# A change to a kernel

A Trainium2 kernel in raw Bass. Each change is traced through the code before it is run; then its result is given, and at the end why.

## The inputs

The reference program's inputs, by name, type and shape:

~~~text
L0_attn_y_all: float32 [2, 2048, 256]
L0_attn_Wq: float32 [256, 256]
L0_attn_bq: float32 [256]
L0_attn_Wk: float32 [256, 256]
L0_attn_bk: float32 [256]
L0_attn_Wv: float32 [256, 256]
L0_attn_bv: float32 [256]
L0_attn_Wo: float32 [256, 256]
L0_attn_bo: float32 [256]
L0_ffn_W_r: float32 [256, 256]
L0_ffn_W_k: float32 [256, 256]
L0_ffn_W_v: float32 [256, 256]
L0_ffn_mu_r: float32 [256]
L0_ffn_mu_k: float32 [256]
~~~

## The kernel

This version passes the check below. Parts that the changes do not touch are left out, as marked.

~~~python
import concourse.bass as bass
from concourse import mybir
from contextlib import ExitStack
def attention_channel_mix_block(nc, y, wq, bq, wk, bk, wv, bv, wo, bo, w_r, w_k, w_v, mu_r, mu_k, out):
    f32, f32r = mybir.dt.float32, mybir.dt.float32r
    ALU, ACT = mybir.AluOpType, mybir.ActivationFunctionType
    B, T, C = y.shape
    P = 128
    KC = C // P
    TG = 4
    GW = TG * P
    GB = T // GW
# ... lines 13 to 18 stand in the diff
    def width(G, c, p):
        return (p + 1) * P if c == G % GB else GW
    y_t = y.rearrange("b (n p) c -> p (b n) c", p=P)
    out_t = out.rearrange("b (n p) c -> p (b n) c", p=P)
    ctx = ExitStack()
    with ctx:
        def sb(name, shape, dt=f32):
            return ctx.enter_context(nc.sbuf_tensor(name, shape, dt))
        def sem(name):
            return ctx.enter_context(nc.semaphore(name))
        x_in = sb("x_in", [P, 2, TG, C])
        xhat = sb("xhat", [P, TG, C])
# ... lines 31 to 37 stand in the diff
        e_row = sb("e_row", [P, T])
        DIAG = [P * (p * (p + 1) // 2) for p in range(TG + 1)]
        e_diag = sb("e_diag", [P, DIAG[TG]])
        e_col = sb("e_col", [P, TG])
        prob = sb("prob", [P, 2, GW])
        pT_hi, pT_lo = sb("pT_hi", [P, 2, GW], f32r), sb("pT_lo", [P, 2, GW], f32r)
        hT = sb("hT", [P, 2, KC, GW + 1])
# ... lines 45 to 50 stand in the diff
        ffn_hi, ffn_lo = sb("ffn_hi", [P, 3, KC, C], f32r), sb("ffn_lo", [P, 3, KC, C], f32r)
        cols = sb("cols", [P, 8, KC])
        BQ, BK, BV, MU_R, MU_K, OM_R, OM_K = range(7)
# ... lines 54 to 56 left out
        b_out = sb("b_out", [P, C])
        ident = sb("ident", [P, P])
        minus_half = sb("minus_half", [P, TG])
        stats = sb("stats", [P, TG, 6])
        mean_var = sb("mean_var", [P, TG, 2])
        var_eps = sb("var_eps", [P, TG])
        rstd = sb("rstd", [P, TG])
        stats2 = sb("stats2", [P, TG, 6])
        mean_var2 = sb("mean_var2", [P, TG, 2])
        var_eps2 = sb("var_eps2", [P, TG])
        rstd2 = sb("rstd2", [P, TG])
        row_max = sb("row_max", [P, 2, TG])
        neg_max = sb("neg_max", [P, TG])
        alpha = sb("alpha", [P, TG])
        row_sum = sb("row_sum", [P, TG])
        part_sum = sb("part_sum", [P, TG])
        inv_sum = sb("inv_sum", [P, TG])
        raw_k, raw_q = h_out[:, 0:2, :], h_out[:, 2:4, :]
        raw_v, raw_o = x1[:, 0:2, :], x1[:, 2:4, :]
        raw_ffn = mix[:, 0:3, :].rearrange("p m (k c) -> p m k c", k=KC)
# ... lines 77 to 101 stand in the diff
        def store(sp, G):
            for i in range(2):
                sp.wait_ge(out_ready, 2 * G + i + 1)
                t = G * TG + 2 * i
                sp.dma_start(out_t[:, t:t + 2, :], h_out[:, 2 * i:2 * i + 2, :]).then_inc(stored, 16)
        @block.sync
        def _(sp):
# ... lines 109 to 123 left out
            store(sp, NG - 1)
            sp.wait_ge(stored, 32 * NG)
        @block.gpsimd
        def _(pool):
            g = nc.gpsimd
            g.memset(ident[:], 0.0).then_inc(const_ready, 1)
            g.memset(minus_half[:], -0.5).then_inc(const_ready, 1)
# ... lines 131 to 148 stand in the diff
                    pool.wait_ge(ff_used, 2 * G + i + 1)
                    s = slice(2 * i, 2 * i + 2)
                    g.tensor_tensor(h_out[:, s, :], h_out[:, s, :], x1[:, s, :], ALU.add).then_inc(out_ready, 1)
            for G in range(NG):
                pool.wait_ge(e_copied, G + 1)
                e0 = (G % GB) * GW
                for p in range(TG):
                    w = (p + 1) * P
                    g.affine_select(out=e_diag[:, DIAG[p]:DIAG[p] + w], in_=e_row[:, e0:e0 + w],
                                    compare_op=ALU.is_ge, fill=MASKED, base=p * P,
                                    pattern=[[-1, w]], channel_multiplier=1).then_inc(mask_ready, 1)
# ... lines 160 to 178 stand in the diff
            a = nc.scalar
            with nc.allow_non_contiguous_dma(reason="vectors of 256 numbers, once"):
                for i, vec in enumerate((bq, bk, bv, mu_r, mu_k)):
                    sc.dma_start(cols[:, i, :], vec.rearrange("(k p) -> p k", p=P)).then_inc(col_loaded, 16)
            for i, (dst, src) in enumerate(((wkT, bank_g[0]), (wqT, bank_g[1]), (wvT, bank_s[0]))):
                sc.wait_ge(fold_ready, i + 1)
                a.activation(dst, src[:].rearrange("p (k c) -> p k c", k=KC), ACT.Copy).then_inc(fold_moved, 1)
            def high(dst, src, done, **kw):
                a.activation(dst, src, ACT.Copy, **kw).then_inc(done, 1)
# ... lines 188 to 190 left out
            def kT_part(G, h):
                sc.wait_ge(kT_ready, KC * G + h + 1)
                if G == 0 and h == 0:
                    sc.wait_ge(fold_split, 3)
                g0 = (G % GB) * GW
                a.activation(kT_hi[:, h, g0:g0 + GW], bank_s[h][:], ACT.Identity, bias=bkq[:, h:h + 1]).then_inc(kT_high, 1)
            def v_part(G, t):
                sc.wait_ge(v_ready, TG * G + t + 1)
                high(v_hi[:, (G % GB) * TG + t, :], (bank_p + bank_o)[t][:, 0:C], v_high)
# ... lines 200 to 206 stand in the diff
            high(wkq_hi[:], bank_s[1][:].rearrange("p (k c) -> p k c", k=KC), fold_moved, scale=SCALE)
            sc.wait_ge(fold_ready, 5)
            for h in range(KC):
                high(wvo_hi[:, h, 0:C], (bank_o[0], bank_o[1])[h][:, 0:C], fold_moved)
            sc.wait_ge(fold_ready, 6)
            high(wvo_hi[:, :, C:C + 1], bank_p[0][:, 0:KC].rearrange("p (k a) -> p k a", a=1), fold_moved, scale=SCALE)
            for h in range(KC):
                kT_part(0, h)
# ... lines 215 to 251 stand in the diff
                def mu_part(j):
                    h, mu = j % KC, (MU_K, MU_R)[j // KC]
                    sc.wait_ge(hT_copied, KC * G + h + 1)
                    high(mix[:, j], hT[:, G % 2, h, 1:GW + 1], mu_done, scale=cols[:, mu, h:h + 1])
                def mix_part(j):
                    sc.wait_ge(mixed, 2 * KC * G + j + 1)
                    high(mix_hi[:, j], mix[:, j], mix_high)
# ... lines 259 to 311 stand in the diff
            def kT_part(G, h):
                dve.wait_ge(kT_high, KC * G + h + 1)
                g0 = (G % GB) * GW
                v.scalar_tensor_tensor(kT_lo[:, h, g0:g0 + GW], bank_s[h][:], bkq[:, h:h + 1],
                                       kT_hi[:, h, g0:g0 + GW].bitcast(f32), ALU.add, ALU.subtract).then_inc(kT_split, 1)
            def v_part(G, t):
                dve.wait_ge(v_high, TG * G + t + 1)
                bank, tile = (bank_p + bank_o)[t], (G % GB) * TG + t
                last = v.tensor_scalar(e_col[:, t:t + 1], bank[:, C:C + 1], e_const[:, 0:1], None, ALU.add)
# ... lines 321 to 331 stand in the diff
            for h in range(KC):
                xT_part(0, h)
            dve.wait_ge(fold_moved, 4)
            v.scalar_tensor_tensor(wkq_lo[:], bank_s[1][:].rearrange("p (k c) -> p k c", k=KC), SCALE,
                                   wkq_hi[:].bitcast(f32), ALU.mult, ALU.subtract).then_inc(fold_split, 1)
            dve.wait_ge(fold_moved, 6)
            for h in range(KC):
                last = v.tensor_tensor(wvo_lo[:, h, 0:C], bank_o[h][:, 0:C], wvo_hi[:, h, 0:C].bitcast(f32), ALU.subtract)
            dve.wait_ge(fold_moved, 7)
            v.scalar_tensor_tensor(wvo_lo[:, :, C:C + 1], bank_p[0][:, 0:KC].rearrange("p (k a) -> p k a", a=1), SCALE,
                                   wvo_hi[:, :, C:C + 1].bitcast(f32), ALU.mult, ALU.subtract).then_inc(fold_split, 1)
            v.tensor_scalar(e_const[:], bank_p[0][:, 2 * KC:2 * KC + 1], SCALE, None, ALU.mult)
            v.tensor_scalar(bkq[:], bank_p[0][:, KC:2 * KC], SCALE, None, ALU.mult).then_inc(fold_split, 1)
            dve.wait_ge(fold_ready, 7)
            v.tensor_tensor(b_out[:], bank_p[1][:, 0:C], bo_rows, ALU.add).then_inc(bias_ready, 1)
            for h in range(KC):
# ... lines 348 to 436 stand in the diff
                    v.scalar_tensor_tensor(mix[:, j], hT[:, G % 2, h, 0:GW], cols[:, om, h:h + 1], mix[:, j],
                                           ALU.mult, ALU.add).then_inc(mixed, 1)
# ... lines 439 to 455 stand in the diff
            mm = nc.tensor.matmul
            def product(dst, parts):
                last = None
                for n, (a_hi, a_lo, b_hi, b_lo) in enumerate(parts):
                    end = n == len(parts) - 1
                    mm(dst, a_hi, b_hi, start=n == 0, stop=False)
                    mm(dst, a_hi, b_lo, start=False, stop=False)
                    last = mm(dst, a_lo, b_hi, start=False, stop=end)
                return last
# ... lines 465 to 471 stand in the diff
                    for t in range(TG):
                        last = nc.tensor.transpose(bank_g[h][:, t * P:(t + 1) * P], xhat[:, t, h * P:(h + 1) * P], ident[:])
                    last.then_inc(xT_ready, 1)
            def kT(G):
                pe.wait_ge(xT_split, KC * (G + 1))
                for h in range(KC):
                    project(bank_s[h][:], wkq_hi, wkq_lo, slice(h * P, (h + 1) * P), xT_hi, xT_lo).then_inc(kT_ready, 1)
            def vv(G):
                if G > 0:
                    pe.wait_ge(o_added, FIRST[G])
                for t in range(TG):
                    rows = slice(t * P, (t + 1) * P)
                    product((bank_p + bank_o)[t][:, 0:C + 2],
                            [(xT_hi[:, k, rows], xT_lo[:, k, rows], wvo_hi[:, k, :], wvo_lo[:, k, :]) for k in range(KC)])\
# ... lines 486 to 530 stand in the diff
                for d in range(KC):
                    for k in range(KC):
                        last = nc.tensor.transpose(bank[:, d * C + k * P:d * C + (k + 1) * P], raw[:, k, d * P:(d + 1) * P], ident[:])
                last.then_inc(fold_ready, 1)
            pe.wait_ge(fold_moved, 3)
            xT(0)
            for h in range(KC):
                for d in range(KC):
                    last = mm(bank_s[1][:, h * C:(h + 1) * C], wkT[:, d, h * P:(h + 1) * P], wqT[:, d, :], start=d == 0, stop=d == KC - 1)
# ... lines 540 to 550 left out
            for d in range(KC):
                last = mm(bank_p[0][:, 2 * KC:2 * KC + 1], cols[:, BK, d:d + 1].to_broadcast([P, P]), cols[:, BQ, d:d + 1],
                          start=d == 0, stop=d == KC - 1)
            last.then_inc(fold_ready, 1)
            for d in range(KC):
                last = mm(bank_p[1][:, 0:C], cols[:, BV, d:d + 1].to_broadcast([P, P]), raw_o[:, d, :], start=d == 0, stop=d == KC - 1)
            last.then_inc(fold_ready, 1)
            pe.wait_ge(fold_split, 1)
            kT(0)
            pe.wait_ge(fold_split, 3)
# ... lines 561 to 570 stand in the diff
                                                   raw_ffn[:, i, d, k * P:(k + 1) * P], ident[:])
# ... lines 572 to 622 stand in the diff
_INS = ["L0_attn_y_all", "L0_attn_Wq", "L0_attn_bq", "L0_attn_Wk", "L0_attn_bk", "L0_attn_Wv", "L0_attn_bv", "L0_attn_Wo",
        "L0_attn_bo", "L0_ffn_W_r", "L0_ffn_W_k", "L0_ffn_W_v", "L0_ffn_mu_r", "L0_ffn_mu_k"]
def kernel(**inputs):
# ... lines 626 to 640 left out
~~~

## The check

Each version is built for the chip and then run in the instruction-level simulator with its race detector on. The run must end, and the outputs must be finite and agree with the reference within bounds. A version can fail by a data race, a semaphore race, a deadlock, NaN or inf, wrong values, a read of memory that it has not written, or a refusal by the build. The simulator fills memory that was never written with NaN and refuses most reads of bytes that still belong to an earlier tile.

## Change 1, to the kernel above

~~~diff
--- before.py
+++ after.py
@@ -13,6 +13,7 @@
     NG = B * GB
     SCALE = float(C) ** -0.5
     MASKED = -3.0e38
+    FFN_SCALE = (1.0, 1.0, 0.5)
     EPS = 1e-5
     STEPS = [[(c, p) for c in range(g + 1) for p in range(TG)] for g in (G % GB for G in range(NG))]
     FIRST = [sum(len(s) for s in STEPS[:G]) for G in range(NG + 1)]
@@ -31,7 +32,7 @@
         o_sum = sb("o_sum", [P, TG, C])
         x1 = sb("x1", [P, TG, C])
         h_out = sb("h_out", [P, TG, C])
-        sig = sb("sig", [P, TG, C])
+        gate = sb("gate", [P, TG, C])
         xT_hi, xT_lo = sb("xT_hi", [P, KC, GW], f32r), sb("xT_lo", [P, KC, GW], f32r)
         kT_hi, kT_lo = sb("kT_hi", [P, KC, T], f32r), sb("kT_lo", [P, KC, T], f32r)
         v_hi, v_lo = sb("v_hi", [P, T // P, C], f32r), sb("v_lo", [P, T // P, C], f32r)
@@ -45,6 +46,7 @@
         mix = sb("mix", [P, 2 * KC, GW])
         mix_hi, mix_lo = sb("mix_hi", [P, 2 * KC, GW], f32r), sb("mix_lo", [P, 2 * KC, GW], f32r)
         act = sb("act", [P, KC, GW])
+        relu = sb("relu", [P, GW])
         act_hi, act_lo = sb("act_hi", [P, KC, GW], f32r), sb("act_lo", [P, KC, GW], f32r)
         wkq_hi, wkq_lo = sb("wkq_hi", [P, KC, C], f32r), sb("wkq_lo", [P, KC, C], f32r)
         wvo_hi, wvo_lo = sb("wvo_hi", [P, KC, C + 2], f32r), sb("wvo_lo", [P, KC, C + 2], f32r)
@@ -77,25 +79,25 @@
         wkT = act[:, 0, :].rearrange("p (k c) -> p k c", k=KC)
         wqT = act[:, 1, :].rearrange("p (k c) -> p k c", k=KC)
         wvT = prob[:, 1, :].rearrange("p (k c) -> p k c", k=KC)
-        bo_rows = sig[:, 0, :]
+        bo_rows = gate[:, 0, :]
         bank_s, bank_p, bank_o, bank_g = [
             [ctx.enter_context(nc.psum_tensor(f"{n}{i}", [P, GW], f32)) for i in range(2)] for n in ("S", "PT", "O", "G")]
-        ffn_bank = (bank_g[1], bank_s[0], bank_s[1])
+        ffn_bank = (bank_g[0], bank_g[1], bank_g[0])
         x_loaded = [sem(f"x_loaded{i}") for i in range(2)]
         (w_loaded, col_loaded, ffn_loaded, stored, const_ready, fold_ready, fold_moved, fold_split,
          bias_ready, ffn_ready, ffn_high, ffn_split, om_ready, stat1, var1_ready, eps1_ready, rstd1_ready, xhat_ready, xb_ready,
          xT_ready, xT_high, xT_split, kT_ready, kT_high, kT_split, v_ready, v_high, v_split, ecol_ready,
          e_ready, e_copied, mask_ready, s_ready, s_used, nmax_ready, exp_done, alpha_done, pT_ready, pT_high,
          pT_split, sum_done, inv_ready, o_ready, o_added, x1_ready, stat2, var2_ready, eps2_ready, rstd2_ready,
-         h_ready, hT_ready, hT_copied, prev_ready, mu_done, mixed, mix_high, mix_split, k_ready, k_relu,
-         squared, act_high, act_split, r_ready, r_exp, sig_plus, sig_ready, ff_ready, ff_used, out_ready) = [sem(n) for n in (
+         h_ready, hT_ready, hT_copied, prev_ready, mu_done, mixed, mix_high, xk_split, xr_split, k_ready, k_relu,
+         squared, act_high, act_split, r_ready, gate_ready, ff_ready, ff_used, out_ready) = [sem(n) for n in (
             "w_loaded col_loaded ffn_loaded stored const_ready fold_ready fold_moved fold_split "
             "bias_ready ffn_ready ffn_high ffn_split om_ready stat1 var1_ready eps1_ready rstd1_ready xhat_ready xb_ready "
             "xT_ready xT_high xT_split kT_ready kT_high kT_split v_ready v_high v_split ecol_ready "
             "e_ready e_copied mask_ready s_ready s_used nmax_ready exp_done alpha_done pT_ready pT_high "
             "pT_split sum_done inv_ready o_ready o_added x1_ready stat2 var2_ready eps2_ready rstd2_ready "
-            "h_ready hT_ready hT_copied prev_ready mu_done mixed mix_high mix_split k_ready k_relu "
-            "squared act_high act_split r_ready r_exp sig_plus sig_ready ff_ready ff_used out_ready").split()]
+            "h_ready hT_ready hT_copied prev_ready mu_done mixed mix_high xk_split xr_split k_ready k_relu "
+            "squared act_high act_split r_ready gate_ready ff_ready ff_used out_ready").split()]
         block = ctx.enter_context(nc.Block())
         def halves(w):
             return w.rearrange("(k p) c -> p k c", p=P)
@@ -131,18 +133,22 @@
             pool.wait_ge(const_ready, 2)
             g.affine_select(out=ident[:], in_=ident[:], compare_op=ALU.not_equal, fill=1.0, base=0,
                             pattern=[[-1, P]], channel_multiplier=1).then_inc(const_ready, 1)
-            def rsqrt(mv, ve, rs, ready, eps_done, done, G):
-                pool.wait_ge(ready, G + 1)
-                g.tensor_scalar(ve[:], mv[:, :, 1], EPS, None, ALU.add).then_inc(eps_done, 1)
-                pool.wait_ge(eps_done, G + 1)
-                g.tensor_tensor(rs[:], ve[:], minus_half[:], ALU.pow).then_inc(done, 1)
+            def rsqrt(mv, ve, rs, ready, eps_done, done, count, tiles):
+                pool.wait_ge(ready, count)
+                g.tensor_scalar(ve[:, tiles], mv[:, tiles, 1], EPS, None, ALU.add).then_inc(eps_done, 1)
+                pool.wait_ge(eps_done, count)
+                g.tensor_tensor(rs[:, tiles], ve[:, tiles], minus_half[:, tiles], ALU.pow).then_inc(done, 1)
+            def rsqrt1(G):
+                rsqrt(mean_var, var_eps, rstd, var1_ready, eps1_ready, rstd1_ready, G + 1, slice(0, TG))
+            def rsqrt2(G, p):
+                rsqrt(mean_var2, var_eps2, rstd2, var2_ready, eps2_ready, rstd2_ready, TG * G + p + 1, slice(p, p + 1))
             def add_bias(G):
-                pool.wait_ge(xhat_ready, G + 1)
+                pool.wait_ge(xhat_ready, TG * (G + 1))
                 pool.wait_ge(bias_ready, 1)
                 for t in range(TG):
                     last = g.tensor_tensor(x_in[:, G % 2, t, :], x_in[:, G % 2, t, :], b_out[:], ALU.add)
                 last.then_inc(xb_ready, 1)
-            rsqrt(mean_var, var_eps, rstd, var1_ready, eps1_ready, rstd1_ready, 0)
+            rsqrt1(0)
             add_bias(0)
             def add_and_release(G):
                 for i in range(2):
@@ -160,19 +166,15 @@
                 if G > 0:
                     add_and_release(G - 1)
                 if G + 1 < NG:
-                    rsqrt(mean_var, var_eps, rstd, var1_ready, eps1_ready, rstd1_ready, G + 1)
+                    rsqrt1(G + 1)
                     add_bias(G + 1)
-                rsqrt(mean_var2, var_eps2, rstd2, var2_ready, eps2_ready, rstd2_ready, G)
-                for j in range(2 * KC):
+                for p in range(TG):
+                    rsqrt2(G, p)
+                for h in range(KC):
+                    j = KC + h
                     pool.wait_ge(mix_high, 2 * KC * G + j + 1)
                     g.tensor_tensor(mix_lo[:, j], mix[:, j], mix_hi[:, j].bitcast(f32), ALU.subtract)\
-                        .then_inc(mix_split, 1)
-                for h in range(KC):
-                    pool.wait_ge(act_high, KC * G + h + 1)
-                    g.tensor_tensor(act[:, h], act[:, h], act[:, h], ALU.mult).then_inc(squared, 1)
-                    pool.wait_ge(squared, KC * G + h + 1)
-                    g.tensor_tensor(act_lo[:, h], act[:, h], act_hi[:, h].bitcast(f32), ALU.subtract)\
-                        .then_inc(act_split, 1)
+                        .then_inc(xr_split, 1)
             add_and_release(NG - 1)
         @block.scalar
         def _(sc):
@@ -200,7 +202,21 @@
             def e_part(G):
                 sc.wait_ge(e_ready, G + 1)
                 g0 = (G % GB) * GW
-                high(e_row[:, g0:g0 + GW], bank_g[0][:], e_copied)
+                high(e_row[:, g0:g0 + GW], bank_p[0][:], e_copied)
+            def exps(G, i):
+                c, p = STEPS[G][i]
+                w, s = width(G, c, p), FIRST[G] + i
+                sc.wait_ge(nmax_ready, s + 1)
+                acc = row_sum if c == 0 else part_sum
+                a.activation(prob[:, s % 2, 0:w], prob[:, s % 2, 0:w], ACT.Exp, bias=neg_max[:, p:p + 1],
+                             accum_out=acc[:, p:p + 1]).then_inc(exp_done, 1)
+                if c > 0:
+                    a.activation(alpha[:, p:p + 1], row_max[:, (c - 1) % 2, p:p + 1], ACT.Exp,
+                                 bias=neg_max[:, p:p + 1])
+            def pT_part(G, i):
+                w, s = width(G, *STEPS[G][i]), FIRST[G] + i
+                sc.wait_ge(pT_ready, s + 1)
+                high(pT_hi[:, s % 2, 0:w], bank_p[s % 2][:, 0:w], pT_high)
             for h in range(KC):
                 xT_part(0, h)
             sc.wait_ge(fold_ready, 4)
@@ -215,37 +231,27 @@
             for t in range(TG):
                 v_part(0, t)
             e_part(0)
+            exps(0, 0)
+            exps(0, 1)
             for i in range(3):
                 sc.wait_ge(ffn_ready, i + 1)
-                high(ffn_hi[:, i], ffn_bank[i][:].rearrange("p (k c) -> p k c", k=KC), ffn_high)
+                high(ffn_hi[:, i], ffn_bank[i][:].rearrange("p (k c) -> p k c", k=KC), ffn_high, scale=FFN_SCALE[i])
             for G in range(NG):
-                steps, base = STEPS[G], FIRST[G]
-                n = len(steps)
+                n = len(STEPS[G])
                 for i in range(n + 1):
-                    if i < n:
-                        c, p = steps[i]
-                        w = width(G, c, p)
-                        s = base + i
-                        sc.wait_ge(nmax_ready, s + 1)
-                        acc = row_sum if c == 0 else part_sum
-                        a.activation(prob[:, s % 2, 0:w], prob[:, s % 2, 0:w], ACT.Exp, bias=neg_max[:, p:p + 1],
-                                     accum_out=acc[:, p:p + 1]).then_inc(exp_done, 1)
-                        if c > 0:
-                            a.activation(alpha[:, p:p + 1], row_max[:, (c - 1) % 2, p:p + 1], ACT.Exp,
-                                         bias=neg_max[:, p:p + 1])
                     if i == n and G + 1 < NG:
                         xT_part(G + 1, 0)
                     if i >= 1:
-                        c, p = steps[i - 1]
-                        w = width(G, c, p)
-                        s = base + i - 1
-                        sc.wait_ge(pT_ready, s + 1)
-                        high(pT_hi[:, s % 2, 0:w], bank_p[s % 2][:, 0:w], pT_high)
+                        pT_part(G, i - 1)
                     if i == n and G + 1 < NG:
                         xT_part(G + 1, 1)
+                    if 2 <= i < n:
+                        exps(G, i)
                 if G + 1 < NG:
                     for h in range(KC):
                         kT_part(G + 1, h)
+                    for t in range(TG):
+                        v_part(G + 1, t)
                 for h in range(KC):
                     sc.wait_ge(hT_ready, KC * G + h + 1)
                     high(hT[:, G % 2, h, 1:GW + 1], bank_g[h][:], hT_copied)
@@ -259,53 +265,54 @@
                 mu_part(0)
                 mu_part(1)
                 if G + 1 < NG:
-                    v_part(G + 1, 0)
-                    v_part(G + 1, 1)
+                    e_part(G + 1)
                 mix_part(0)
                 mix_part(1)
-                if G + 1 < NG:
-                    v_part(G + 1, 2)
-                    v_part(G + 1, 3)
                 mu_part(2)
                 mu_part(3)
                 if G + 1 < NG:
-                    e_part(G + 1)
+                    exps(G + 1, 0)
                 mix_part(2)
+                if G + 1 < NG:
+                    exps(G + 1, 1)
                 mix_part(3)
                 for h in range(KC):
                     sc.wait_ge(k_ready, KC * G + h + 1)
-                    a.activation(act[:, h], bank_s[h][:], ACT.Relu).then_inc(k_relu, 1)
+                    a.activation(relu[:], bank_g[h][:], ACT.Relu).then_inc(k_relu, 1)
                     sc.wait_ge(k_relu, KC * G + h + 1)
-                    a.activation(act_hi[:, h], act[:, h], ACT.Square).then_inc(act_high, 1)
+                    a.activation(act[:, h], relu[:], ACT.Square).then_inc(squared, 1)
+                    sc.wait_ge(squared, KC * G + h + 1)
+                    high(act_hi[:, h], act[:, h], act_high)
                 for i in range(2):
                     sc.wait_ge(r_ready, 2 * G + i + 1)
-                    a.activation(sig[:, 2 * i:2 * i + 2, :], bank_g[i][:].rearrange("p (t c) -> p t c", c=C),
-                                 ACT.Exp, scale=-1.0).then_inc(r_exp, 1)
+                    a.activation(gate[:, 2 * i:2 * i + 2, :], bank_o[i][:].rearrange("p (t c) -> p t c", c=C),
+                                 ACT.Tanh, scale=0.5).then_inc(gate_ready, 1)
         @block.vector
         def _(dve):
             v = nc.vector
             def low(dst, src, hi, done):
                 v.tensor_tensor(dst, src, hi.bitcast(f32), ALU.subtract).then_inc(done, 1)
-            def norm_stats(src, st, mv, t):
-                v.bn_stats(st[:, t, :], src).then_inc(stat1 if st is stats else stat2, 1)
-            def aggregate(st, mv, stat, done, G):
-                dve.wait_ge(stat, TG * (G + 1))
+            def ln1_stats(G, t):
+                if t == 0:
+                    dve.wait_ge(x_loaded[G % 2], 16 * (G // 2 + 1))
+                v.bn_stats(stats[:, t, :], x_in[:, G % 2, t, :]).then_inc(stat1, 1)
+            def ln1_variance(G):
+                dve.wait_ge(stat1, TG * (G + 1))
                 for t in range(TG):
-                    last = v.bn_aggr(mv[:, t, :], st[:, t, :])
-                last.then_inc(done, 1)
-            def ln1(G, part):
-                if part == 0:
-                    dve.wait_ge(x_loaded[G % 2], 16 * (G // 2 + 1))
-                    for t in range(TG):
-                        v.bn_stats(stats[:, t, :], x_in[:, G % 2, t, :]).then_inc(stat1, 1)
-                if part == 1:
-                    aggregate(stats, mean_var, stat1, var1_ready, G)
-                if part == 2:
+                    last = v.bn_aggr(mean_var[:, t, :], stats[:, t, :])
+                last.then_inc(var1_ready, 1)
+            def ln1_apply(G, t):
+                if t == 0:
                     dve.wait_ge(rstd1_ready, G + 1)
-                    for t in range(TG):
-                        last = v.tensor_scalar(xhat[:, t, :], x_in[:, G % 2, t, :], mean_var[:, t, 0:1],
-                                               rstd[:, t:t + 1], ALU.subtract, ALU.mult)
-                    last.then_inc(xhat_ready, 1)
+                v.tensor_scalar(xhat[:, t, :], x_in[:, G % 2, t, :], mean_var[:, t, 0:1], rstd[:, t:t + 1],
+                                ALU.subtract, ALU.mult).then_inc(xhat_ready, 1)
+            def ln1_plan(n):
+                if n == TG:
+                    return {0: [(ln1_stats, 0), (ln1_stats, 1)], 1: [(ln1_stats, 2), (ln1_stats, 3), (ln1_variance,)],
+                            2: [(ln1_apply, 0), (ln1_apply, 1)], 3: [(ln1_apply, 2), (ln1_apply, 3)]}
+                plan = {t: [(ln1_stats, t)] for t in range(TG)}
+                plan[TG - 1] += [(ln1_variance,)]
+                return plan | {TG + t: [(ln1_apply, t)] for t in range(TG)}
             def xT_part(G, h):
                 dve.wait_ge(xT_high, KC * G + h + 1)
                 low(xT_lo[:, h], bank_g[h][:], xT_hi[:, h], xT_split)
@@ -321,11 +328,13 @@
                 if t == TG - 1:
                     last.then_inc(ecol_ready, 1)
                 low(v_lo[:, tile, :], bank[:, 0:C], v_hi[:, tile, :], v_split)
-            ln1(0, 0)
-            ln1(0, 1)
+            for t in range(TG):
+                ln1_stats(0, t)
+            ln1_variance(0)
             v.memset(wvo_hi[:, :, C:C + 2].bitcast(f32), 0.0).then_inc(om_ready, 1)
             v.memset(wvo_lo[:, :, C:C + 2].bitcast(f32), 0.0).then_inc(om_ready, 1)
-            ln1(0, 2)
+            for t in range(TG):
+                ln1_apply(0, t)
             dve.wait_ge(col_loaded, 80)
             v.tensor_scalar(cols[:, OM_R:OM_K + 1, :], cols[:, MU_R:MU_K + 1, :], -1.0, 1.0, ALU.mult, ALU.add)\
                 .then_inc(om_ready, 1)
@@ -348,89 +357,103 @@
                 kT_part(0, h)
             for t in range(TG):
                 v_part(0, t)
-            for i in range(3):
-                dve.wait_ge(ffn_high, i + 1)
-                low(ffn_lo[:, i], ffn_bank[i][:].rearrange("p (k c) -> p k c", k=KC), ffn_hi[:, i], ffn_split)
+            def scores(G, i):
+                c, p = STEPS[G][i]
+                w, s = width(G, c, p), FIRST[G] + i
+                if c == G % GB:
+                    dve.wait_ge(mask_ready, TG * G + p + 1)
+                    e_s = e_diag[:, DIAG[p]:DIAG[p] + w]
+                else:
+                    e_s = e_row[:, c * GW:c * GW + w]
+                dve.wait_ge(s_ready, s + 1)
+                before = MASKED if c == 0 else row_max[:, (c - 1) % 2, p:p + 1]
+                v.tensor_tensor_reduce(out=prob[:, s % 2, 0:w], in0=bank_s[s % 2][:, 0:w], in1=e_s, scale=1.0,
+                                       scalar=before, op0=ALU.add, op1=ALU.max,
+                                       accum_out=row_max[:, c % 2, p:p + 1]).then_inc(s_used, 1)
+                dve.wait_ge(s_used, s + 1)
+                v.tensor_scalar(neg_max[:, p:p + 1], row_max[:, c % 2, p:p + 1], -1.0, None, ALU.mult)\
+                    .then_inc(nmax_ready, 1)
+            def pT_part(G, i):
+                c, p = STEPS[G][i]
+                w, s = width(G, c, p), FIRST[G] + i
+                dve.wait_ge(pT_high, s + 1)
+                low(pT_lo[:, s % 2, 0:w], bank_p[s % 2][:, 0:w], pT_hi[:, s % 2, 0:w], pT_split)
+                if c > 0:
+                    v.scalar_tensor_tensor(row_sum[:, p:p + 1], row_sum[:, p:p + 1], alpha[:, p:p + 1],
+                                           part_sum[:, p:p + 1], ALU.mult, ALU.add).then_inc(sum_done, 1)
+            def o_part(G, i):
+                c, p = STEPS[G][i]
+                s = FIRST[G] + i
+                o = bank_o[s % 2][:, 0:C]
+                dve.wait_ge(o_ready, s + 1)
+                if c == 0:
+                    v.tensor_copy(o_sum[:, p, :], o).then_inc(o_added, 1)
+                else:
+                    v.scalar_tensor_tensor(o_sum[:, p, :], o_sum[:, p, :], alpha[:, p:p + 1], o,
+                                           ALU.mult, ALU.add).then_inc(o_added, 1)
+                if c == G % GB:
+                    v.reciprocal(inv_sum[:, p:p + 1], row_sum[:, p:p + 1]).then_inc(inv_ready, 1)
+                    dve.wait_ge(inv_ready, TG * G + p + 1)
+                    dve.wait_ge(o_added, s + 1)
+                    if p == 0:
+                        dve.wait_ge(xb_ready, G + 1)
+                        if G > 0:
+                            dve.wait_ge(out_ready, 2 * G)
+                    v.scalar_tensor_tensor(x1[:, p, :], o_sum[:, p, :], inv_sum[:, p:p + 1],
+                                           x_in[:, G % 2, p, :], ALU.mult, ALU.add).then_inc(x1_ready, 1)
+                    dve.wait_ge(x1_ready, TG * G + p + 1)
+                    v.bn_stats(stats2[:, p, :], x1[:, p, :]).then_inc(stat2, 1)
+                    dve.wait_ge(stat2, TG * G + p + 1)
+                    v.bn_aggr(mean_var2[:, p, :], stats2[:, p, :]).then_inc(var2_ready, 1)
+            def h_part(G, p):
+                dve.wait_ge(rstd2_ready, TG * G + p + 1)
+                if G > 0 and p == 0:
+                    dve.wait_ge(stored, 32 * G)
+                v.tensor_scalar(h_out[:, p, :], x1[:, p, :], mean_var2[:, p, 0:1], rstd2[:, p:p + 1],
+                                ALU.subtract, ALU.mult).then_inc(h_ready, 1)
             def out_part(G):
                 for i in range(2):
                     dve.wait_ge(ff_ready, 2 * G + i + 1)
-                    dve.wait_ge(sig_ready, 2 * G + i + 1)
-                    v.tensor_tensor(h_out[:, 2 * i:2 * i + 2, :], bank_g[i][:].rearrange("p (t c) -> p t c", c=C),
-                                    sig[:, 2 * i:2 * i + 2, :], ALU.mult).then_inc(ff_used, 1)
+                    v.scalar_tensor_tensor(h_out[:, 2 * i:2 * i + 2, :].rearrange("p t c -> p (t c)"),
+                                           gate[:, 2 * i:2 * i + 2, :].rearrange("p t c -> p (t c)"), 1.0, bank_g[i][:],
+                                           ALU.add, ALU.mult).then_inc(ff_used, 1)
+            scores(0, 0)
+            scores(0, 1)
+            for i in range(3):
+                dve.wait_ge(ffn_high, i + 1)
+                v.scalar_tensor_tensor(ffn_lo[:, i], ffn_bank[i][:].rearrange("p (k c) -> p k c", k=KC), FFN_SCALE[i],
+                                       ffn_hi[:, i].bitcast(f32), ALU.mult, ALU.subtract).then_inc(ffn_split, 1)
             for G in range(NG):
-                steps, base = STEPS[G], FIRST[G]
-                n = len(steps)
-                g = G % GB
+                n, g = len(STEPS[G]), G % GB
+                plan = ln1_plan(n) if G + 1 < NG else {}
                 for i in range(n + 2):
-                    if i < n:
-                        c, p = steps[i]
-                        w, s = width(G, c, p), base + i
-                        if c == g:
-                            dve.wait_ge(mask_ready, TG * G + p + 1)
-                            e_s = e_diag[:, DIAG[p]:DIAG[p] + w]
-                        else:
-                            e_s = e_row[:, c * GW:c * GW + w]
-                        dve.wait_ge(s_ready, s + 1)
-                        before = MASKED if c == 0 else row_max[:, (c - 1) % 2, p:p + 1]
-                        v.tensor_tensor_reduce(out=prob[:, s % 2, 0:w], in0=bank_s[s % 2][:, 0:w], in1=e_s, scale=1.0,
-                                               scalar=before, op0=ALU.add, op1=ALU.max,
-                                               accum_out=row_max[:, c % 2, p:p + 1]).then_inc(s_used, 1)
-                        dve.wait_ge(s_used, s + 1)
-                        v.tensor_scalar(neg_max[:, p:p + 1], row_max[:, c % 2, p:p + 1], -1.0, None, ALU.mult)\
-                            .then_inc(nmax_ready, 1)
-                    if i == 0 and G > 0:
-                        out_part(G - 1)
+                    if 2 <= i < n:
+                        scores(G, i)
                     if i == n and G + 1 < NG:
                         xT_part(G + 1, 0)
                     if 1 <= i <= n:
-                        c, p = steps[i - 1]
-                        w, s = width(G, c, p), base + i - 1
-                        dve.wait_ge(pT_high, s + 1)
-                        low(pT_lo[:, s % 2, 0:w], bank_p[s % 2][:, 0:w], pT_hi[:, s % 2, 0:w], pT_split)
-                        if c > 0:
-                            v.scalar_tensor_tensor(row_sum[:, p:p + 1], row_sum[:, p:p + 1], alpha[:, p:p + 1],
-                                                   part_sum[:, p:p + 1], ALU.mult, ALU.add).then_inc(sum_done, 1)
+                        pT_part(G, i - 1)
+                    for what, *args_ in plan.get(i, ()):
+                        what(G + 1, *args_)
+                    if i == 1 and G > 0:
+                        out_part(G - 1)
                     if i == n and G + 1 < NG:
                         xT_part(G + 1, 1)
                     if i >= 2:
-                        c, p = steps[i - 2]
-                        s = base + i - 2
-                        o = bank_o[s % 2][:, 0:C]
-                        dve.wait_ge(o_ready, s + 1)
-                        if c == 0:
-                            v.tensor_copy(o_sum[:, p, :], o).then_inc(o_added, 1)
-                        else:
-                            v.scalar_tensor_tensor(o_sum[:, p, :], o_sum[:, p, :], alpha[:, p:p + 1], o,
-                                                   ALU.mult, ALU.add).then_inc(o_added, 1)
-                        if c == g:
-                            v.reciprocal(inv_sum[:, p:p + 1], row_sum[:, p:p + 1]).then_inc(inv_ready, 1)
-                            dve.wait_ge(inv_ready, TG * G + p + 1)
-                            dve.wait_ge(o_added, s + 1)
-                            if p == 0:
-                                dve.wait_ge(xb_ready, G + 1)
-                                if G > 0:
-                                    dve.wait_ge(out_ready, 2 * G)
-                            v.scalar_tensor_tensor(x1[:, p, :], o_sum[:, p, :], inv_sum[:, p:p + 1],
-                                                   x_in[:, G % 2, p, :], ALU.mult, ALU.add).then_inc(x1_ready, 1)
-                            dve.wait_ge(x1_ready, TG * G + p + 1)
-                            v.bn_stats(stats2[:, p, :], x1[:, p, :]).then_inc(stat2, 1)
-                    if G + 1 < NG and 1 <= i <= 3:
-                        ln1(G + 1, i - 1)
-                aggregate(stats2, mean_var2, stat2, var2_ready, G)
+                        o_part(G, i - 2)
+                    if i >= n - 1:
+                        h_part(G, i - (n - 1))
                 if g == 0:
                     v.memset(hT[:, G % 2, :, 0:1], 0.0).then_inc(prev_ready, 1)
                 else:
                     v.tensor_copy(hT[:, G % 2, :, 0:1], hT[:, (G - 1) % 2, :, GW:GW + 1]).then_inc(prev_ready, 1)
-                dve.wait_ge(rstd2_ready, G + 1)
-                if G > 0:
-                    dve.wait_ge(stored, 32 * G)
-                for t in range(TG):
-                    last = v.tensor_scalar(h_out[:, t, :], x1[:, t, :], mean_var2[:, t, 0:1], rstd2[:, t:t + 1],
-                                           ALU.subtract, ALU.mult)
-                last.then_inc(h_ready, 1)
-                if G + 1 < NG:
-                    for h in range(KC):
-                        kT_part(G + 1, h)
+                if G + 1 < NG:
+                    kT_part(G + 1, 0)
+                h_part(G, TG - 1)
+                if G + 1 < NG:
+                    kT_part(G + 1, 1)
+                    for t in range(TG):
+                        v_part(G + 1, t)
                 def mix_part(j):
                     h, om = j % KC, (OM_K, OM_R)[j // KC]
                     dve.wait_ge(mu_done, 2 * KC * G + j + 1)
@@ -439,17 +462,18 @@
                 dve.wait_ge(prev_ready, G + 1)
                 mix_part(0)
                 mix_part(1)
-                if G + 1 < NG:
-                    for t in range(TG):
-                        v_part(G + 1, t)
+                for h in range(KC):
+                    dve.wait_ge(mix_high, 2 * KC * G + h + 1)
+                    low(mix_lo[:, h], mix[:, h], mix_hi[:, h], xk_split)
+                if G + 1 < NG:
+                    scores(G + 1, 0)
                 mix_part(2)
+                if G + 1 < NG:
+                    scores(G + 1, 1)
                 mix_part(3)
-                for i in range(2):
-                    dve.wait_ge(r_exp, 2 * G + i + 1)
-                    s = sig[:, 2 * i:2 * i + 2, :]
-                    v.tensor_scalar(s, s, 1.0, None, ALU.add).then_inc(sig_plus, 1)
-                    dve.wait_ge(sig_plus, 2 * G + i + 1)
-                    v.reciprocal(s, s).then_inc(sig_ready, 1)
+                for h in range(KC):
+                    dve.wait_ge(act_high, KC * G + h + 1)
+                    low(act_lo[:, h], act[:, h], act_hi[:, h], act_split)
             out_part(NG - 1)
         @block.tensor
         def _(pe):
@@ -465,7 +489,7 @@
             def project(dst, w_hi, w_lo, cols_, x_hi, x_lo):
                 return product(dst, [(w_hi[:, k, cols_], w_lo[:, k, cols_], x_hi[:, k, :], x_lo[:, k, :]) for k in range(KC)])
             def xT(G):
-                pe.wait_ge(xhat_ready, G + 1)
+                pe.wait_ge(xhat_ready, TG * (G + 1))
                 if G >= 2:
                     pe.wait_ge(ff_used, 2 * (G - 1))
                 for h in range(KC):
@@ -486,45 +510,67 @@
                         .then_inc(v_ready, 1)
             def e(G):
                 pe.wait_ge(ecol_ready, G + 1)
-                if G > 0:
-                    pe.wait_ge(hT_copied, KC * G)
+                pe.wait_ge(v_split, TG * (G + 1))
                 for t in range(TG):
-                    last = nc.tensor.transpose(bank_g[0][:, t * P:(t + 1) * P], e_col[:, t:t + 1].to_broadcast([P, P]), ident[:])
+                    last = nc.tensor.transpose(bank_p[0][:, t * P:(t + 1) * P], e_col[:, t:t + 1].to_broadcast([P, P]), ident[:])
                 last.then_inc(e_ready, 1)
             def hTr(G):
-                pe.wait_ge(h_ready, G + 1)
+                pe.wait_ge(h_ready, TG * (G + 1))
                 for h in range(KC):
                     for t in range(TG):
                         last = nc.tensor.transpose(bank_g[h][:, t * P:(t + 1) * P], h_out[:, t, h * P:(h + 1) * P], ident[:])
                     last.then_inc(hT_ready, 1)
             def kk(G):
-                pe.wait_ge(mix_split, 2 * KC * G + KC)
-                if G + 1 < NG:
-                    pe.wait_ge(kT_split, KC * (G + 2))
-                for h in range(KC):
-                    project(bank_s[h][:], ffn_hi[:, 0], ffn_lo[:, 0], slice(h * P, (h + 1) * P),
+                pe.wait_ge(xk_split, KC * (G + 1))
+                for h in range(KC):
+                    project(bank_g[h][:], ffn_hi[:, 0], ffn_lo[:, 0], slice(h * P, (h + 1) * P),
                             mix_hi[:, 0:KC], mix_lo[:, 0:KC]).then_inc(k_ready, 1)
-            def rr(G):
-                pe.wait_ge(mix_split, 2 * KC * (G + 1))
-                if G + 1 < NG:
-                    pe.wait_ge(e_copied, G + 2)
+            def by_rows(banks, x_hi, x_lo, w_hi, w_lo, done):
                 for i in range(2):
                     for t in range(2 * i, 2 * i + 2):
                         rows = slice(t * P, (t + 1) * P)
-                        last = product(bank_g[i][:, (t % 2) * C:(t % 2 + 1) * C],
-                                       [(mix_hi[:, KC + k, rows], mix_lo[:, KC + k, rows], ffn_hi[:, 1, k, :], ffn_lo[:, 1, k, :])
-                                        for k in range(KC)])
-                    last.then_inc(r_ready, 1)
+                        last = product(banks[i][:, (t % 2) * C:(t % 2 + 1) * C],
+                                       [(x_hi[:, k, rows], x_lo[:, k, rows], w_hi[:, k, :], w_lo[:, k, :]) for k in range(KC)])
+                    last.then_inc(done, 1)
+            def rr(G):
+                pe.wait_ge(xr_split, KC * (G + 1))
+                if G + 1 == NG:
+                    pe.wait_ge(o_added, FIRST[NG])
+                by_rows(bank_o, mix_hi[:, KC:], mix_lo[:, KC:], ffn_hi[:, 1], ffn_lo[:, 1], r_ready)
             def ff(G):
                 pe.wait_ge(act_split, KC * (G + 1))
-                pe.wait_ge(r_exp, 2 * (G + 1))
-                for i in range(2):
-                    for t in range(2 * i, 2 * i + 2):
-                        rows = slice(t * P, (t + 1) * P)
-                        last = product(bank_g[i][:, (t % 2) * C:(t % 2 + 1) * C],
-                                       [(act_hi[:, k, rows], act_lo[:, k, rows], ffn_hi[:, 2, k, :], ffn_lo[:, 2, k, :])
-                                        for k in range(KC)])
-                    last.then_inc(ff_ready, 1)
+                by_rows(bank_g, act_hi, act_lo, ffn_hi[:, 2], ffn_lo[:, 2], ff_ready)
+            def scores(G, i):
+                c, p = STEPS[G][i]
+                s, rows = FIRST[G] + i, slice(p * P, (p + 1) * P)
+                keys = slice(c * GW, c * GW + max(width(G, c, p), 2 * P))
+                if i >= 2:
+                    pe.wait_ge(s_used, s - 1)
+                else:
+                    pe.wait_ge(kT_split, KC * (G + 1))
+                product(bank_s[s % 2][:, 0:keys.stop - keys.start],
+                        [(xT_hi[:, k, rows], xT_lo[:, k, rows], kT_hi[:, k, keys], kT_lo[:, k, keys]) for k in range(KC)])\
+                    .then_inc(s_ready, 1)
+            def pT(G, i):
+                s = FIRST[G] + i
+                pe.wait_ge(exp_done, s + 1)
+                if i == 0:
+                    pe.wait_ge(e_copied, G + 1)
+                for b in range(width(G, *STEPS[G][i]) // P):
+                    last = nc.tensor.transpose(bank_p[s % 2][:, b * P:(b + 1) * P], prob[:, s % 2, b * P:(b + 1) * P], ident[:])
+                last.then_inc(pT_ready, 1)
+            def pv(G, i):
+                c, p = STEPS[G][i]
+                s = FIRST[G] + i
+                pe.wait_ge(pT_split, s + 1)
+                if i >= 2:
+                    pe.wait_ge(o_added, s - 1)
+                elif G > 0:
+                    pe.wait_ge(gate_ready, 2 * G)
+                product(bank_o[s % 2][:, 0:C],
+                        [(pT_hi[:, s % 2, b * P:(b + 1) * P], pT_lo[:, s % 2, b * P:(b + 1) * P],
+                          v_hi[:, c * TG + b, :], v_lo[:, c * TG + b, :]) for b in range(width(G, c, p) // P)])\
+                    .then_inc(o_ready, 1)
             pe.wait_ge(const_ready, 3)
             for i, (raw, bank, need) in enumerate(((raw_k, bank_g[0], 32), (raw_q, bank_g[1], 32), (raw_v, bank_s[0], 80))):
                 pe.wait_ge(w_loaded, need if i else 80)
@@ -561,10 +607,12 @@
             pe.wait_ge(bias_ready, 1)
             vv(0)
             e(0)
+            scores(0, 0)
+            scores(0, 1)
             pe.wait_ge(ffn_loaded, 48)
             for i in range(3):
-                if i == 1:
-                    pe.wait_ge(kT_split, KC)
+                if i == 2:
+                    pe.wait_ge(ffn_split, 1)
                 for k in range(KC):
                     for d in range(KC):
                         last = nc.tensor.transpose(ffn_bank[i][:, k * C + d * P:k * C + (d + 1) * P],
@@ -572,51 +620,26 @@
                 last.then_inc(ffn_ready, 1)
             pe.wait_ge(ffn_split, 3)
             for G in range(NG):
-                steps, base = STEPS[G], FIRST[G]
-                n, g = len(steps), G % GB
-                pe.wait_ge(kT_split, KC * (G + 1))
-                if G > 0:
-                    pe.wait_ge(k_relu, KC * G)
+                n = len(STEPS[G])
                 for i in range(n + 2):
-                    if i < n:
-                        c, p = steps[i]
-                        s, rows = base + i, slice(p * P, (p + 1) * P)
-                        w = max(width(G, c, p), 2 * P)
-                        keys = slice(c * GW, c * GW + w)
-                        if i >= 2:
-                            pe.wait_ge(s_used, s - 1)
-                        product(bank_s[s % 2][:, 0:w],
-                                [(xT_hi[:, k, rows], xT_lo[:, k, rows], kT_hi[:, k, keys], kT_lo[:, k, keys]) for k in range(KC)])\
-                            .then_inc(s_ready, 1)
-                    if i == 0 and G > 0:
-                        ff(G - 1)
+                    if 2 <= i < n:
+                        scores(G, i)
                     if i == n and G + 1 < NG:
                         xT(G + 1)
                     if 1 <= i <= n:
-                        c, p = steps[i - 1]
-                        s = base + i - 1
-                        pe.wait_ge(exp_done, s + 1)
-                        if i == 1:
-                            pe.wait_ge(v_split, TG * (G + 1))
-                        for b in range(width(G, c, p) // P):
-                            last = nc.tensor.transpose(bank_p[s % 2][:, b * P:(b + 1) * P], prob[:, s % 2, b * P:(b + 1) * P], ident[:])
-                        last.then_inc(pT_ready, 1)
+                        pT(G, i - 1)
+                    if i == 1 and G > 0:
+                        ff(G - 1)
                     if i >= 2:
-                        c, p = steps[i - 2]
-                        s = base + i - 2
-                        pe.wait_ge(pT_split, s + 1)
-                        if i >= 4:
-                            pe.wait_ge(o_added, s - 1)
-                        product(bank_o[s % 2][:, 0:C],
-                                [(pT_hi[:, s % 2, b * P:(b + 1) * P], pT_lo[:, s % 2, b * P:(b + 1) * P],
-                                  v_hi[:, c * TG + b, :], v_lo[:, c * TG + b, :]) for b in range(width(G, c, p) // P)])\
-                            .then_inc(o_ready, 1)
+                        pv(G, i - 2)
                 if G + 1 < NG:
                     kT(G + 1)
+                    vv(G + 1)
                 hTr(G)
                 if G + 1 < NG:
-                    vv(G + 1)
                     e(G + 1)
+                    scores(G + 1, 0)
+                    scores(G + 1, 1)
                 kk(G)
                 rr(G)
             ff(NG - 1)
~~~

### Trace

1. The diff, in order.
- FFN_SCALE is added, `sig` becomes `gate`, and `relu` [P, GW] is new.
- `ffn_bank` moves to G0, G1, G0. `mix_split` becomes `xk_split` and `xr_split`, and `r_exp`, `sig_plus` and `sig_ready` become `gate_ready`.
- Pool: rsqrt2 runs per tile, Pool keeps only `mix_lo` for j = 2, 3, and `act_lo` leaves.
- ACT: `e_part` reads bank_p[0], `exps(G+1, 0/1)` move into the tail of iteration G, relu/square/copy run through `relu`, and the gate is Tanh.
- DVE: LN1 is planned per step, and h_part, the early `scores(G+1, 0/1)`, the xk and act low parts and a fused output are placed anew.
- PE: e uses bank_p[0], kk uses bank_g, rr uses bank_o, and scores 0 and 1 are issued before kk and rr.

2. Arithmetic of the gate. Sigmoid(r) is 0.5·(1 + tanh(r/2)). ACT computes `ACT.Tanh, scale=0.5`, DVE computes (gate + 1.0)·bank_g, and ffn index 2 carries 0.5 in both its high part (`scale=FFN_SCALE[i]`) and its low part (`FFN_SCALE[i] ... ALU.mult, ALU.subtract`). ff uses index 2. The product is right. Each of these DVE instructions has one PSUM tensor input, within the limit the Trainium skill's PSUM page gives.

3. Setup banks. Does ffn transpose 2 overwrite G0 too early? PE waits `ffn_split, 1`, which DVE raises after ACT's high copy. Transposes 0 and 1 follow kT(0), whose `xT_split` wait releases G0 and G1. e(0) on bank_p[0] waits `v_split` 4, and bkq and e_const were read before `fold_split` 3. Closed.

4. Bank_o. rr(G) writes O0 and O1 after e(G+1), which waited `v_split, TG * (G + 2)` in its own numbering, so vv(G+1) has been read. The last group waits `o_added, FIRST[NG]`. pv(G, 0) and pv(G, 1) wait `gate_ready, 2 * G`, so ACT has read rr(G-1). No conflict appears.

5. Bank_g. The order is ff(G-1), xT(G+1), hTr(G), kk(G), ff(G).
- xT(G+1) waits `ff_used` 2G for G+1 ≥ 2, and for G+1 = 1 `ffn_split` 3 applies.
- hTr(G) follows the `xT_split` wait of kT(G+1). In the last group, `h_ready` comes from DVE after out_part(G-1).
- kk(G) waits `xk_split`, which lies behind `mu_done` and so behind `hT_copied` for both halves.
- ff(G) waits `act_split`, behind the relu reads.
All are ordered.

6. Bank_p and prob. pT(G, 0) waits `e_copied`. pT(s) follows pv(s-2), which waited `pT_split` s-1, so its bank is free. DVE scores(G, i) writes prob[i%2] after pT_part(i-2) waited `pT_high`, so PE has read the old contents. At the boundary between groups, every pT_part of G precedes scores(G+1, 0) on DVE.

7. LN1 and LN2 counts. For n = 4 the plan puts stats at 0 and 1, variance at 1, and applies at 2 and 3. Pool's add_bias(G+1) needs `xhat_ready` 4(G+2), reached at i = 3 before `h_part(G, 0)` in the same iteration, so rsqrt2(G, 0) can follow. For n = 8 the applies stand at 4 to 7 and h_part(G, 0) at 7, again after the plan. `rsqrt2` counts TG·G + p + 1 against one `var2_ready` per tile. They match.

8. Does out_part(G-1) at i = 1 feed x1 in time? DVE raises `ff_used` 2G at i = 1, Pool adds and raises `out_ready` 2G, and o_part(G, 0) waits for it at i = 2. Pool's rsqrt1(G+1) is behind that add, and ln1_apply at i = 2 comes after out_part. Closed.

9. The early scores against Pool's queue. ACT's order in the tail of iteration G is mu 0, mu 1, e_part(G+1), mix 0, mix 1, mu 2, mu 3, `exps(G + 1, 0)`, mix_part(2), exps(G+1, 1), mix_part(3). DVE's order is the xk low parts, `scores(G + 1, 0)`, mix_part(2), `scores(G + 1, 1)`, mix_part(3). Scores begins: `if c == G % GB: dve.wait_ge(mask_ready, TG * G + p + 1)`. Who raises that count, and from where in its queue?

10. `mask_ready` comes only from the affine_selects at the head of Pool's iteration for the same group. Pool's previous iteration ends with `pool.wait_ge(mix_high, 2 * KC * G + j + 1)` for j = 2, 3.
- G = 0 first: scores(0, 0) needs mask 1, and Pool's iteration 0 starts with the selects once `e_copied` is 1. No cycle.
- A middle group inside a batch, G+1 with (G+1) % GB = 1: step 0 has c = 0, which differs from 1. The scores read e_row and wait for no mask. No cycle.
- A batch's first group, G+1 = GB: step 0 has c = 0 and (G+1) % GB = 0, so DVE waits `mask_ready` 4·GB + 1, while completed Pool iterations have given exactly 4·GB.

11. Following that last case with GB = 2, G = 1, G+1 = 2.
- DVE stands at scores(2, 0), waiting `mask_ready` 9 with 8 given. Its mix_part(2) is behind it.
- ACT stands at exps(2, 0), waiting `nmax_ready` FIRST[2] + 1 = 13. Its mix_part(2) copy is behind it, and would also need `mixed` from DVE.
- Pool, in iteration 1, waits `mix_high` 4·1 + 2 + 1 = 7, while ACT has given 6 (mix 0 and 1). The selects for group 2 are behind this wait.
- PE passes scores(2, 0) and (2, 1), can reach kk(1), and then waits at rr(1) for `xr_split`, which only Pool raises.
The Trainium skill's PSUM page calls the ScalarE, VectorE and GpSimdE queues strict FIFO, so none of them steps past its wait. The wait cycle Pool → ACT → DVE → Pool has no outside increment and depends on no timing.

12. Does the old order avoid it? It placed the next group's scores after all of mix_part, so Pool could finish its mix_lo work and reach the selects. The cycle is new.

13. When is it met? It needs a G+1 < NG that is a multiple of GB, hence B ≥ 2. The value of B stands in no line of the code, but the inputs list `L0_attn_y_all` as [2, 2048, 256], which gives B = 2. The code carries B everywhere (`NG = B * GB`, `"b (n p) c -> p (b n) c"`, the hT memset for `g == 0` against a copy otherwise), which points to several batches. With B = 1 the cycle would not occur.

14. Weighing. Bank reuse, counts and arithmetic trace clean; the only fault found is the circular wait at a batch boundary, certain on every schedule if B ≥ 2. For a pass, the riskiest access would be rr on bank_o, closed by e's `v_split` wait. The forecast is a hang at the first group of the second batch.

Verdict before the run: it deadlocks (chance of passing: 12 in 100).

### Result

The version deadlocked.

~~~text
DeadlockException: Deadlock detected!
simulate(): machine quiescent with 54 timeline(s) still parked — deadlock:
  core 0 I-2123: parked on SemWait { wait: SyncWait { sync_type: semaphore, id: 133, ant_name: Some("mask_ready"), wait_mode: sem_ge_imm, wait_value: Some(17), wait_reg: None }, receive_overhead_ns: 11 }
  core 0 I-306: parked on SemWait { wait: SyncWait { sync_type: semaphore, id: 157, ant_name: Some("mix_high"), wait_mode: sem_ge_imm, wait_value: Some(15), wait_reg: None }, receive_overhead_ns: 35 }
  core 0 I-4383: parked on SemWait { wait: SyncWait { sync_type: semaphore, id: 159, ant_name: Some("xr_split"), wait_mode: sem_ge_imm, wait_value: Some(8), wait_reg: None }, receive_overhead_ns: 29 }
[cut]
~~~

## Trying a fix

Step 11 found it: `mask_ready` 17 is DVE at scores(4, 0), `mix_high` 15 Pool, and `xr_split` 8 PE at rr(3), so likely GB = 4. The message is cut. The next selects must precede Pool's mix_lo waits; moving them there keeps the early scores.

~~~diff
--- before.py
+++ after.py
@@ -156,5 +156,5 @@
                     s = slice(2 * i, 2 * i + 2)
                     g.tensor_tensor(h_out[:, s, :], h_out[:, s, :], x1[:, s, :], ALU.add).then_inc(out_ready, 1)
-            for G in range(NG):
+            def masks(G):
                 pool.wait_ge(e_copied, G + 1)
                 e0 = (G % GB) * GW
@@ -164,4 +164,6 @@
                                     compare_op=ALU.is_ge, fill=MASKED, base=p * P,
                                     pattern=[[-1, w]], channel_multiplier=1).then_inc(mask_ready, 1)
+            masks(0)
+            for G in range(NG):
                 if G > 0:
                     add_and_release(G - 1)
@@ -171,4 +173,6 @@
                 for p in range(TG):
                     rsqrt2(G, p)
+                if G + 1 < NG:
+                    masks(G + 1)
                 for h in range(KC):
                     j = KC + h
~~~

ACT's `e_part(G + 1)` precedes its mix copies and needs only Pool's rsqrt2 results, so Pool reaches the selects without the blocked copies. The new risk is overwriting `e_diag` early, but the last `var2_ready` of G follows every DVE scores(G, i). Counts and space stay as they were. Groups past the first batch have not run with this change, so a hidden fault there remains possible; a pass is likelier. Chance of passing: 88 in 100.

The patched version failed with a data race.

~~~text
RaceCondition: Single-core race (core 0)
READ(gate) without proper synchronization with prior op WRITE(gate) which is Activation instruction #438, but this READ is only synchronized with Activation instructions through #437.
Prior Instruction I-1315 : ACT Activation wait:S[r_ready]>=15 out=[dt.float32@gate_set:[[1024, 128], [1, 512]]] in=[dt.float32@O0_set:[[512, 128], [1, 512]], 0, 0.5, 0] func=ActivationFunctionType.Tanh  update:S[gate_ready]++1
Current Instruction I-2856 : DVE TensorScalarPtr wait:S[ff_ready]>=15 out=[dt.float32@h_out_set:[[1024, 128], [1, 512]]] in=[dt.float32@gate_set:[[1024, 128], [1, 512]], 1, dt.float32@G0_set:[[512, 128], [1, 512]]] op0=AluOpType.add reverse0=False op1=AluOpType.mult reverse1=False apply_transpose=False is_tensor_scalar_addr=False is_scalar_tensor_tensor=True is_tensor_tensor_scan=False negate_second_output=False  update:S[ff_used]++1
~~~

### A second try, on top of the first

The first fault is gone: the run passes the batch boundary, and the race it hid now shows. `r_ready` 15 and `ff_ready` 15 are 2·7 + 0 + 1, so ACT's Tanh and DVE's out_part meet at G = 7, i = 0, evidently the last group. `ff_ready` comes from ff, which waits `act_split`; that chain reaches ACT only through `act_high`, one instruction before the Tanh. Earlier groups are covered because out_part(G-1) follows pT_part(G, 0), whose `pT_high` wait lies behind both Tanh writes; `out_part(NG - 1)` has no such wait. The change dropped the `sig_ready` wait from out_part without putting `gate_ready` in its place. A repair must make DVE wait for each half of `gate`; out_part's loop covers both halves and every group.

~~~diff
--- before.py
+++ after.py
@@ -419,4 +419,5 @@
                 for i in range(2):
                     dve.wait_ge(ff_ready, 2 * G + i + 1)
+                    dve.wait_ge(gate_ready, 2 * G + i + 1)
                     v.scalar_tensor_tensor(h_out[:, 2 * i:2 * i + 2, :].rearrange("p t c -> p (t c)"),
                                            gate[:, 2 * i:2 * i + 2, :].rearrange("p t c -> p (t c)"), 1.0, bank_g[i][:],
~~~

ACT raises `gate_ready` once per half, so 2·G + i + 1 counts exactly the Tanh that wrote the half being read. The increment for the second half follows the first in ACT's order, so the count does not race. No cycle arises: rr precedes ff on PE, and the Tanh needs only rr. The remaining risk is a further fault in the last group's tail or in the final values; a pass is much likelier. Chance of passing: 92 in 100.

The patched version passed the check.

The run confirms the two parts together; on a chip the patched version was not run. Both faults are cured. Pool's `mix_lo` now queues behind four selects, and `dve.wait_ge(gate_ready, 2 * NG)` before `out_part(NG - 1)` would do as well. The first try's "needs only Pool's rsqrt2 results" is false: `vv(G + 1)`, ahead of e on PE, also needs `rsqrt1(G + 1)` through `xhat_ready`; that too precedes the selects.

## Why change 1 failed

For the hang, the deciding rule is in-order queues, as step 11 cites it, applied to the code's waits. The kernel before the change issued the next scores after every `mix_part`, so Pool could leave its `mix_lo` loop. A chip would hang too (not run).

For the race, the rule is that engines synchronize only through semaphores, from the Trainium skill's architecture overview. Before the change, `sig_ready` in `out_part` covered the gate.

The trace in hindsight. The forecast was right. Steps 9 to 11 decided it; step 11's GB = 2 was an example. The result bears out step 13: a batch's first group after group 0 exists, so B ≥ 2.

The trace missed the second fault, which the first try's run then showed: `out_part(NG - 1)` reads `gate` without a wait that covers its writer. Step 2 checked the gate's arithmetic and step 8 whether `out_part` feeds x1 in time, neither of them the wait between the write of `gate` and its read, and step 14's weighing left that ordering out. Step 8's "o_part(G, 0) waits for it at i = 2" holds only where G % GB is 0: the `out_ready` wait stands under `if c == G % GB`, so in other groups it comes at i = n - 2, which is later, and the step's conclusion stands. In step 10 the last four of the 4·GB counts come from an iteration that Pool has begun but not completed.

To carry over. When the next group's work is moved ahead of the current group's tail on some queues, check on the remaining queue that what it waits for is not issued behind a wait on that tail, at the batch's first group as well as a middle one. When a wait is dropped, check the last group too, where no later group's waits stand in for it.
